# A change to a kernel

A Trainium2 kernel in Tile for eight cores. Each change is traced through the code before it is run; then its result is given, and at the end why.

## The inputs

From the reference program:

~~~python
kernel_name = 'mk_rec_standalone_d1_rec_r8_8570af'
_drawn_inputs = setup_float32
def setup_float32(seed: int=0):
    np.random.seed(seed)
    _w = jnp.asarray
    def _rec_inputs():
        import jax
        import jax.numpy as jnp
        _rk = jax.random.key(0)
        r_x = -0.000611745 + 1.00059 * jax.random.normal(jax.random.fold_in(_rk, 1), (512, 39, 32), jnp.float32)
        return r_x
    r_x = _rec_inputs()
    def _L0_rec_setup():
        import jax, jax.numpy as jnp
        import numpy as np
        LAYER_SIZE = [200, 200, 200]
        SPLIT_HALF = True
        key = jax.random.key(0)
        ks = jax.random.split(key, 8)
        B, F0, D = (256, 39, 32)
        field_nums = [F0]
        for i, s in enumerate(LAYER_SIZE):
            field_nums.append(s // 2 if SPLIT_HALF and i != len(LAYER_SIZE) - 1 else s)
        inp = {'x': jax.random.normal(ks[0], (B, F0, D), dtype=jnp.float32)}
        for i, s in enumerate(LAYER_SIZE):
            fan_in = field_nums[i] * F0
            scale = float(np.sqrt(6.0 / (fan_in + s)))
            inp[f'W{i}'] = jax.random.uniform(ks[1 + i], (fan_in, s), dtype=jnp.float32, minval=-scale, maxval=scale)
            inp[f'b{i}'] = jnp.zeros((s,), dtype=jnp.float32)
        return inp
    _L0_rec_all = _L0_rec_setup()
    _L0_rec_in = {k: v for k, v in _L0_rec_all.items() if k in ('W0', 'W1', 'W2', 'b0', 'b1', 'b2')}
    del _L0_rec_all
    return {'r_x': r_x, 'L0_rec_W0': _L0_rec_in['W0'], 'L0_rec_W1': _L0_rec_in['W1'], 'L0_rec_W2': _L0_rec_in['W2'], 'L0_rec_b0': _L0_rec_in['b0'], 'L0_rec_b1': _L0_rec_in['b1'], 'L0_rec_b2': _L0_rec_in['b2']}
def setup_float32(seed=0):
    import zlib
    import numpy as np
    out = dict(_drawn_inputs(seed))
    spreads = {'L0_rec_b0': (0.0, 0.1), 'L0_rec_b1': (0.0, 0.1), 'L0_rec_b2': (0.0, 0.1)}
    factors = {}
    for name, (base, spread) in spreads.items():
        noise = np.random.default_rng([zlib.crc32(name.encode()), seed]).standard_normal(out[name].shape)
        drawn = base * np.exp(spread * noise) if base else spread * noise
        out[name] = jnp.asarray(drawn.astype(out[name].dtype))
    for name, factor in factors.items():
        out[name] = (out[name] * factor).astype(out[name].dtype)
    return out
def setup_inputs():
    return {k: jnp.asarray(v).astype(jnp.bfloat16) for k, v in setup_float32(0).items()}
~~~

## The kernel

This version passes the check below.

~~~python
from contextlib import ExitStack
import ml_dtypes
import numpy as np
import concourse.bass as bass
from concourse import mybir
from concourse.masks import make_identity
BF = mybir.dt.bfloat16
F32 = mybir.dt.float32
MUL = mybir.AluOpType.mult
ADD = mybir.AluOpType.add
RELU = mybir.ActivationFunctionType.Relu
COPY = mybir.ActivationFunctionType.Copy
ET = mybir.EngineType
NB = 64
T = 512
NG = 4
F = 39
SUB = T // 128
NWARM = 12
LEAD = 10
NH = 5
def input_shard_spec():
    return {"r_x": (("core_a", "core_b", "hbm"), None, None)}
def l0_tables():
    lab = [c // 2 if c % 2 == 0 else 7 + c // 2 for c in range(13)]
    sel = np.zeros((117, 7, 117), np.float32)
    msk = np.zeros((117, 20), np.float32)
    for p in range(117):
        k, m = divmod(p, F)
        pi = lab[m % 13]
        for t in range(7):
            ina = t <= pi <= t + 6
            c = 2 * t if ina else (2 * t + 1 if t < 6 else 2 * pi + 1)
            sel[13 * k + c, t, p] = 1.0
            v = 0.5 if lab[c] == pi else 1.0
            if ina:
                msk[p, t] = v
            elif t < 6:
                msk[p, 7 + t] = v
            else:
                msk[p, 13 + pi] = v
    return sel.reshape(117, 7 * 117).astype(ml_dtypes.bfloat16), msk
def kernel(tc, ins, outs):
    nc = tc.nc
    x, out = ins["r_x"], outs[0]
    W = [ins["L0_rec_W0"], ins["L0_rec_W1"], ins["L0_rec_W2"]]
    B = [ins["L0_rec_b0"], ins["L0_rec_b1"], ins["L0_rec_b2"]]
    NT_ = NB * 32
    xd = nc.dram_tensor("xd", [40, NT_], BF)
    hd = [[nc.dram_tensor(f"hd{l}_{g}", [100, T], BF) for g in range(NG)] for l in range(2)]
    sel_np, msk_np = l0_tables()
    selc = nc.inline_tensor(sel_np, "selc")
    mskc = nc.inline_tensor(msk_np, "mskc")
    SP, AC, PL = nc.sync, nc.scalar, nc.gpsimd
    with ExitStack() as es:
        con = es.enter_context(tc.tile_pool(name="con", bufs=1))
        zp = es.enter_context(tc.tile_pool(name="zp", bufs=7))
        z0p = es.enter_context(tc.tile_pool(name="z0p", bufs=14))
        wk = es.enter_context(tc.tile_pool(name="wk", bufs=4))
        pa = es.enter_context(tc.tile_pool(name="pa", bufs=4, space=bass.MemoryType.PSUM))
        pt = es.enter_context(tc.tile_pool(name="pt", bufs=3, space=bass.MemoryType.PSUM))
        po = es.enter_context(tc.tile_pool(name="po", bufs=1, space=bass.MemoryType.PSUM))
        ident = con.tile([128, 128], BF, name="ident")
        ones4 = con.tile([128, 124], BF, name="ones4")
        sel = con.tile([117, 7 * 117], BF, name="sel")
        msk = con.tile([117, 20], F32, name="msk")
        XA = con.tile([117, NT_], BF, name="XA")
        X = con.tile([128, 10, NT_], BF, name="X")
        XR = con.tile([64, NT_], BF, name="XR")
        WN = con.tile([117, 13, 200], BF, name="WN")
        WT = con.tile([117, 13, 200], BF, name="WT")
        WE = con.tile([117, 6, 200], BF, name="WE")
        WG = con.tile([117, 7, 200], BF, name="WG")
        gscr = con.tile([1, 1], BF, name="gscr")
        warm = con.tile([128, 256], BF, name="warm")
        W0 = con.tile([128, 7, 200], BF, name="W0")
        WL = [con.tile([128, 10, 3, 200], BF, name=f"WL{l}") for l in range(2)]
        WR = [con.tile([64, 200], BF, name=f"WR{l}") for l in range(2)]
        H = [con.tile([128, 3, T], BF, name=f"H{i}") for i in range(NH)]
        H9 = [con.tile([128, 3, T], BF, name=f"H9_{i}") for i in range(NH)]
        HR = [con.tile([64, T], BF, name=f"HR{i}") for i in range(NH)]
        zb = [con.tile([128, T], BF, name=f"zb{g}") for g in range(NG)]
        osum = po.tile([64, 400], F32, name="osum")
        es.enter_context(tc.manual_schedule(engines={ET.PE, ET.DVE, ET.Activation, ET.SP, ET.Pool}))
        def load_xa(g, eng):
            for mm in range(3):
                eng.dma_start(XA[F * mm:F * mm + F, g * T:(g + 1) * T].rearrange("m (b d) -> m b d", d=32),
                              x[g * T // 32:(g + 1) * T // 32].rearrange("b m d -> m b d"))
        w0 = W[0].rearrange("(m k c) o -> k m c o", k=3, c=13)
        w0t = W[0].rearrange("(k c m) o -> k m c o", k=3, c=13)
        CH = ((0, 6), (6, 13))
        def load_wn(eng):
            for k in range(3):
                eng.dma_start(WN[F * k:F * k + F, :, :].rearrange("m c o -> m (c o)"),
                              w0[k].rearrange("m c o -> m (c o)"))
        def load_wt(ch, eng):
            c0, c1 = CH[ch]
            for k in range(3):
                eng.dma_start(WT[F * k:F * k + F, c0:c1, :], w0t[k, :, c0:c1, :])
        load_xa(0, SP)
        AC.dma_start(sel[:], selc[:, :])
        load_wn(SP)
        AC.dma_start(msk[:], mskc[:, :])
        nc.vector.memset(warm[:], 1.0)
        for g in range(NG):
            nc.vector.memset(zb[g][96:128, :], 1.0)
        junk = wk.tile([128, 1], BF, name="junk")
        nc.scalar.activation(junk[:], warm[:, 0:1], COPY)
        wps = pt.tile([128, T], F32, name="ps", tag="tp")
        for i in range(NWARM):
            nc.tensor.matmul(wps[:, 0:256], warm[:, 0:128], warm[:], start=True, stop=True)
        make_identity(nc, ident[:])
        PL.memset(ones4[:], 0.0)
        for c in range(4):
            PL.memset(ones4[32 * c:32 * c + 32, 60 + c:61 + c], 1.0)
        load_wt(0, SP)
        load_xa(1, SP)
        load_wt(1, SP)
        SP.dma_start(xd[0:F, :].rearrange("m (b d) -> m b d", d=32), x.rearrange("b m d -> m b d"))
        SP.dma_start(W0[117:118, 0, :], B[0].rearrange("(a o) -> a o", a=1))
        for k in range(3):
            SP.dma_start(XA[F * k:F * k + F, 2 * T:], xd[0:F, 2 * T:])
        PL.memset(XR[32:64, :], 1.0)
        for i in range(NH):
            PL.memset(HR[i][32:64, :], 1.0)
        def bc(ap, n, reps):
            return ap.rearrange("c (o t) -> o c t", o=1).to_broadcast([n, ap.shape[0], ap.shape[1]])
        def rep(ap, n):
            return ap.rearrange("c (o t) -> c o t", o=1).to_broadcast([ap.shape[0], n, ap.shape[1]])
        def load_X(t0, t1, eng):
            for g in range(4):
                eng.dma_start(X[32 * g:32 * g + 32, 0:9, t0:t1], bc(xd[g:36:4, t0:t1], 32, 9))
            eng.dma_start(X[0:96, 9, t0:t1], rep(xd[36:39, t0:t1], 32))
            eng.dma_start(X[96:128, 9, t0:t1], xd[0:32, t0:t1])
            eng.dma_start(XR[0:39, t0:t1], xd[0:F, t0:t1])
            eng.dma_start(XR[39:60, t0:t1],
                          xd[32:39, t0:t1].rearrange("c (o t) -> o c t", o=1).to_broadcast([3, 7, t1 - t0]))
        def load_W(l, eng, step):
            w = W[l + 1]
            for j0 in range(0, 9, step):
                for g in range(4):
                    eng.dma_start(
                        WL[l][32 * g:32 * g + 32, j0:j0 + step, :, :],
                        w.rearrange("(m n) o -> m n o", n=100)[4 * j0 + g:4 * (j0 + step):4, 0:96, :]
                        .rearrange("j (q i) o -> q j (i o)", i=3))
            eng.dma_start(
                WL[l][0:96, 9, :, :],
                w.rearrange("(m n) o -> m n o", n=100)[36:39, 0:96, :].rearrange("m (q i) o -> m q (i o)", i=3))
            eng.dma_start(
                WL[l][96:128, 9, :, :],
                w.rearrange("(m n) o -> m n o", n=100)[0:32, 96:99, :].rearrange("m i o -> m (i o)"))
            eng.dma_start(WR[l][0:39, :], w.rearrange("(m n) o -> m n o", n=100)[:, 99, :])
            eng.dma_start(WR[l][39:60, :], w.rearrange("(m n) o -> n m o", n=100)[96:99, 32:39, :])
            eng.dma_start(WR[l][60:61, :], B[l + 1].rearrange("(a o) -> a o", a=1))
        load_X(0, T, SP)
        load_W(0, SP, 9)
        def gate(ap):
            PL.tensor_copy(gscr[:], ap)
        after = {(0, 0): lambda: load_X(T, 2 * T, PL), (0, 3): lambda: load_W(1, PL, 9),
                 (1, 0): lambda: load_X(2 * T, 3 * T, PL), (1, 1): lambda: load_X(3 * T, 4 * T, PL)}
        first = [True]
        def accs():
            return [pa.tile([128, 2, 200], F32, name="acc", tag="acc") for _ in range(SUB // 2)]
        def mm4(acc, ztile, K, wap, k, nk):
            for s in range(SUB):
                nc.tensor.matmul(
                    acc[s // 2][:, s % 2, :], ztile[0:K, s * 128:(s + 1) * 128], wap,
                    start=(k == 0 and s % 2 == 0), stop=(k == nk - 1), skip_group_check=True)
        hcnt = [0]
        hcur = {}
        def relu(l, g, acc):
            rr = []
            for a in range(SUB // 2):
                r = wk.tile([128, 2, 200], BF, name="r", tag="r")
                nc.scalar.activation(r[:], acc[a][:], RELU)
                rr.append(r)
            return rr
        def finish(l, g, rr, last):
            if l < 2:
                tp = pt.tile([128, T], BF, name="tp", tag="tp")
                for s in range(SUB):
                    nc.tensor.transpose(tp[0:100, s * 128:(s + 1) * 128], rr[s // 2][:, s % 2, 0:100], ident[:])
                ht = wk.tile([128, T], BF, name="ht", tag="ht")
                nc.scalar.activation(ht[0:100, :], tp[0:100, :], COPY)
                h = hd[l][g]
                SP.dma_start(h[:, :], ht[0:100, :])
            lo, w = (100, 100) if l < 2 else (0, 200)
            for s in range(SUB):
                gs = g * SUB + s
                nc.tensor.matmul(
                    osum[:, 100 * l:100 * l + w], ones4[:, 60 - 4 * gs:124 - 4 * gs],
                    rr[s // 2][:, s % 2, lo:200], start=first[0], stop=(last and s == SUB - 1),
                    skip_group_check=True)
                first[0] = False
            if l < 2:
                b = hcnt[0] % NH
                hcnt[0] += 1
                for r in range(4):
                    SP.dma_start(H[b][32 * r:32 * r + 32, :, :], h[0:96, :].rearrange("(q i) t -> q i t", i=3))
                SP.dma_start(H9[b][96:128, :, :], bc(h[96:99, :], 32, 3))
                SP.dma_start(HR[b][0:39, :], h[99:100, :].to_broadcast([39, T]))
                SP.dma_start(HR[b][39:60, :], rep(h[96:99, :], 7))
                hcur[(l, g)] = b
                if (l, g) in after:
                    gate(rr[0][0:1, 0, 0:1])
                    after[(l, g)]()
        def z_sel(n):
            g, t = divmod(n, 7)
            ps = pt.tile([128, T], F32, name="ps", tag="tp")
            xa = XA[0:117, g * T:(g + 1) * T]
            nc.tensor.matmul(ps[0:117, :], sel[:, 117 * t:117 * t + 117], XA[0:117, g * T:(g + 1) * T],
                             start=True, stop=True)
            z = zb[g] if t == 0 else z0p.tile([128, T], BF, name="z0", tag="z0")
            if n % 2 == 1:
                xb = wk.tile([128, T], BF, name="xb", tag="xb")
                nc.scalar.activation(xb[0:117, :], ps[0:117, :], COPY)
                nc.vector.tensor_tensor(z[0:117, :], xa, xb[0:117, :], MUL)
            else:
                nc.vector.tensor_tensor(z[0:117, :], xa, ps[0:117, :], MUL)
            return z
        def fold_add(ch):
            c0, c1 = CH[ch]
            nc.vector.tensor_tensor(WN[:, c0:c1, :], WN[:, c0:c1, :], WT[:, c0:c1, :], ADD)
        def fold_scale(ch):
            for t in range(3 * ch, 3 * ch + 3):
                nc.scalar.activation(WE[:, t, :], WN[:, 2 * t, :], COPY, scale=msk[:, t:t + 1])
        def fold_comb(ch):
            for t in range(3 * ch, 3 * ch + 3):
                nc.vector.scalar_tensor_tensor(
                    W0[0:117, t, :], WN[:, 2 * t + 1, :], msk[:, 7 + t:8 + t], WE[:, t, :], MUL, ADD)
        def fold6():
            nc.scalar.activation(WG[:, 6, :], WN[:, 12, :], COPY, scale=msk[:, 6:7])
            PL.tensor_tensor(
                WG[:, 0:6, :], WN[:, 1:12:2, :],
                msk[:, 13:19].rearrange("p (c o) -> p c o", o=1).to_broadcast([117, 6, 200]), MUL)
        def fold6_sum():
            nc.vector.tensor_tensor(WG[:, 0:3, :], WG[:, 0:3, :], WG[:, 3:6, :], ADD)
            nc.vector.tensor_tensor(WG[:, 1:3, :], WG[:, 1:3, :], WG[:, 0:7:6, :], ADD)
            nc.vector.tensor_tensor(W0[0:117, 6, :], WG[:, 1, :], WG[:, 2, :], ADD)
        pend = [None]
        def flush():
            if pend[0] is not None:
                finish(*pend[0])
                pend[0] = None
        def layer(l, g):
            acc = accs()
            t0 = g * T
            b = hcur[(l - 1, g)]
            for j in range(10):
                z = zp.tile([128, 3, T], BF, name="z", tag="z")
                for p0, p1, hh in ((0, 128, H),) if j < 9 else ((0, 96, H), (96, 128, H9)):
                    nc.vector.tensor_tensor(
                        z[p0:p1], X[p0:p1, j:j + 1, t0:t0 + T].to_broadcast([p1 - p0, 3, T]), hh[b][p0:p1], MUL)
                for i in range(3):
                    mm4(acc, z[:, i, :], 128, WL[l - 1][:, j, i, :], 3 * j + i, 31)
                if j == 0:
                    flush()
            z = z0p.tile([128, T], BF, name="z0", tag="z0")
            nc.vector.tensor_tensor(z[0:61, :], XR[0:61, t0:t0 + T], HR[b][0:61, :], MUL)
            mm4(acc, z, 61, WR[l - 1][0:61, :], 30, 31)
            pend[0] = (l, g, relu(l, g, acc), l == 2 and g == NG - 1)
        zs = []
        def more(k):
            for _ in range(k):
                if len(zs) < 28:
                    zs.append(z_sel(len(zs)))
        more(5)
        fold_add(0)
        more(1)
        fold_scale(0)
        more(1)
        fold_comb(0)
        more(3)
        fold_add(1)
        more(1)
        fold_scale(1)
        fold6()
        mo = [(0, 0), (0, 1), (0, 2), (1, 0), (1, 1), (1, 2)] + [(g, c) for g in range(2) for c in range(3, 7)]
        mo += [(g, c) for g in range(2, 4) for c in range(7)]
        acc = {}
        for n, (g, c) in enumerate(mo):
            if c == 0:
                acc[g] = accs()
            K = 118 if c == 0 else 117
            mm4(acc[g], zs[7 * g + c], K, W0[0:K, c, :], c, 7)
            more(1)
            if n == 0:
                fold_comb(1)
            if n == 3:
                fold6_sum()
            if (g, c) in ((1, 5), (2, 2), (3, 2)):
                flush()
            if c == 6:
                pend[0] = (0, g, relu(0, g, acc[g]), False)
        order = [(1, 0), (1, 1), (2, 0), (1, 2), (2, 1), (1, 3), (2, 2), (2, 3)]
        for l, g in order:
            layer(l, g)
        flush()
        mine = con.tile([64, 400], BF, name="mine")
        every = con.tile([64, 8, 400], BF, name="every")
        nc.vector.tensor_copy(mine[:], osum[:])
        with tc.collective(replica_groups=[list(range(8))], shared_outs=[every[:]], sems=1) as cc:
            (recv,) = cc.sems
            inc = cc.remote_dma_broadcast_einops(every[:], mine[:], remote_sem=recv, repeat="R p f -> S p R f")
            cc.wait_inc(recv, inc, acquire=[every[:]])
        SP.dma_start(out.rearrange("(r p) f -> p r f", r=8), every[:])
~~~

## The check

Each version is built for the chip and then run in the instruction-level simulator with its race detector on. The run must end, and the outputs must be finite and agree with the reference within bounds. A version can fail by a data race, a semaphore race, a deadlock, NaN or inf, wrong values, a read of memory that it has not written, or a refusal by the build. The simulator fills memory that was never written with NaN and refuses most reads of bytes that still belong to an earlier tile. Tile gives a tile its slot at its first write; tiles of one tag take their slots in the order in which the code first writes them, while other ready work may be reordered; a deadlock over slots is found when the kernel is built.

## Change 1, to the kernel above

~~~diff
--- before.py
+++ after.py
@@ -98,7 +98,8 @@
             for k in range(3):
                 eng.dma_start(WT[F * k:F * k + F, c0:c1, :], w0t[k, :, c0:c1, :])
         load_xa(0, SP)
-        AC.dma_start(sel[:], selc[:, :])
+        AC.dma_start(sel[:, 0:234], selc[:, 0:234])
+        AC.dma_start(sel[:, 234:], selc[:, 234:])
         load_wn(SP)
         AC.dma_start(msk[:], mskc[:, :])
         nc.vector.memset(warm[:], 1.0)
@@ -121,8 +122,7 @@
         for k in range(3):
             SP.dma_start(XA[F * k:F * k + F, 2 * T:], xd[0:F, 2 * T:])
         PL.memset(XR[32:64, :], 1.0)
-        for i in range(NH):
-            PL.memset(HR[i][32:64, :], 1.0)
+        PL.memset(HR[0][32:64, :], 1.0)
         def bc(ap, n, reps):
             return ap.rearrange("c (o t) -> o c t", o=1).to_broadcast([n, ap.shape[0], ap.shape[1]])
         def rep(ap, n):
@@ -156,8 +156,8 @@
         load_W(0, SP, 9)
         def gate(ap):
             PL.tensor_copy(gscr[:], ap)
-        after = {(0, 0): lambda: load_X(T, 2 * T, PL), (0, 3): lambda: load_W(1, PL, 9),
-                 (1, 0): lambda: load_X(2 * T, 3 * T, PL), (1, 1): lambda: load_X(3 * T, 4 * T, PL)}
+        after = {(0, 2): lambda: load_X(T, 2 * T, PL), (1, 0): lambda: load_W(1, PL, 9),
+                 (1, 1): lambda: load_X(2 * T, 3 * T, PL), (2, 0): lambda: load_X(3 * T, 4 * T, PL)}
         first = [True]
         def accs():
             return [pa.tile([128, 2, 200], F32, name="acc", tag="acc") for _ in range(SUB // 2)]
@@ -184,6 +184,9 @@
                 nc.scalar.activation(ht[0:100, :], tp[0:100, :], COPY)
                 h = hd[l][g]
                 SP.dma_start(h[:, :], ht[0:100, :])
+            if (l, g) in after:
+                gate(rr[0][0:1, 0, 0:1])
+                after[(l, g)]()
             lo, w = (100, 100) if l < 2 else (0, 200)
             for s in range(SUB):
                 gs = g * SUB + s
@@ -201,9 +204,6 @@
                 SP.dma_start(HR[b][0:39, :], h[99:100, :].to_broadcast([39, T]))
                 SP.dma_start(HR[b][39:60, :], rep(h[96:99, :], 7))
                 hcur[(l, g)] = b
-                if (l, g) in after:
-                    gate(rr[0][0:1, 0, 0:1])
-                    after[(l, g)]()
         def z_sel(n):
             g, t = divmod(n, 7)
             ps = pt.tile([128, T], F32, name="ps", tag="tp")
@@ -211,7 +211,9 @@
             nc.tensor.matmul(ps[0:117, :], sel[:, 117 * t:117 * t + 117], XA[0:117, g * T:(g + 1) * T],
                              start=True, stop=True)
             z = zb[g] if t == 0 else z0p.tile([128, T], BF, name="z0", tag="z0")
-            if n % 2 == 1:
+            if n % 4 == 2:
+                PL.tensor_tensor(z[0:117, :], xa, ps[0:117, :], MUL)
+            elif n % 2 == 1:
                 xb = wk.tile([128, T], BF, name="xb", tag="xb")
                 nc.scalar.activation(xb[0:117, :], ps[0:117, :], COPY)
                 nc.vector.tensor_tensor(z[0:117, :], xa, xb[0:117, :], MUL)
@@ -275,6 +277,8 @@
         more(1)
         fold_scale(1)
         fold6()
+        for i in range(1, NH):
+            PL.memset(HR[i][32:64, :], 1.0)
         mo = [(0, 0), (0, 1), (0, 2), (1, 0), (1, 1), (1, 2)] + [(g, c) for g in range(2) for c in range(3, 7)]
         mo += [(g, c) for g in range(2, 4) for c in range(7)]
         acc = {}
~~~

### Trace

1. The hunks in order.
   - Hunk 1 splits the `sel` load into columns 0:234 and 234:819, both on the Activation queue.
   - Hunk 2 keeps only the `HR[0][32:64, :]` memset at its early place on Pool.
   - Hunk 3 rekeys `after`: (0,2) loads X columns T to 2T, (1,0) loads W for layer 2, (1,1) loads X 2T to 3T, (2,0) loads X 3T to 4T.
   - Hunks 4 and 5 move the gate and its loads in `finish` from after the H loads to just after the `hd` store, outside the second `if l < 2`.
   - Hunk 6 makes `z_sel` with `n % 4 == 2` issue `PL.tensor_tensor(z[0:117, :], xa, ps[0:117, :], MUL)`; `ps` comes from pool `pt`.
   - Hunk 7 puts the memsets of HR[1] to HR[4] after `fold6()`.

2. Split `sel`. 7 * 117 = 819 columns; 0:234 and 234:819 cover all of them, with equal widths on both sides. Matmul t reads columns 117t to 117t+117; t = 1 ends at 234, t = 2 starts at 234, so no matmul straddles the cut. The two destinations are disjoint, and Tile tracks each read against its writer. Nothing is left unwritten.

3. HR memsets. Does each memset still come before the DMA into the same rows? `SP.dma_start(HR[b][0:39, :], ...)` and `HR[b][39:60, :]` overlap rows 32:60 of the memset, so the memset must come first to not destroy data. In the code the new loop stands after `fold6()` and before the `mo` loop. The first `finish` is reached by `flush()` at (1,5) in `mo`, with `hcnt[0]` 0, so b = 0; b = 1 follows at (2,2). All are written in the code after the memsets, so the order holds by dependency. The start partition 32 with 32 partitions is unchanged.

4. Order of loads against layer reads. The order is (1,0), (1,1), (2,0), (1,2), (2,1), (1,3), (2,2), (2,3). `layer(l, g)` flushes the previous group at j = 0, after its own first z and matmuls.
   - The `mo` loop flushes (0,0) at (1,5), (0,1) at (2,2), (0,2) at (3,2). Group 0 ends at mo index 9, where c = 6 for g = 0; (1,5) is index 12, so `pend` is set by then.
   - At (3,2), `finish(0,2)` issues `load_X(T, 2T)`. `layer(1,1)` reads X columns T:2T later. Written first.
   - `layer(1,0)` at j = 0 flushes (0,3); that key is gone, so nothing is loaded.
   - `layer(1,1)` at j = 0 flushes (1,0): `load_W(1, PL, 9)`, which writes WL[1] and WR[1].
   - `layer(2,0)` at j = 0 reads `WL[1][:, 0, 0, :]`; that load was emitted in the previous layer. It also reads `hcur[(1,0)]`, set in the same flush. It then flushes (1,1): `load_X(2T, 3T)`.
   - `layer(1,2)` reads X columns 2T:3T from j = 0 on: written one layer earlier. Its flush of (2,0) issues `load_X(3T, 4T)`.

5. Does (2,0) reach the gate? The block now stands outside the `l < 2` guard, so l = 2 enters it: `gate(rr[0][0:1, 0, 0:1])` with rr from `relu(2, 0, acc)`. Then `layer(2,1)` uses t0 = T, loaded already. `layer(1,3)` uses 3T:4T, loaded two layers before. Every X region has a writer ahead of its first reader, and each key is in `order`. The keys' loads do not depend on `h`, so moving them above `hd` reads changes no data.

6. Gate: `PL.tensor_copy(gscr[:], ap)` with ap in `r` (pool `wk`, SBUF, BF). Legal for Pool. It is one more reader of slot `r`; there are 4 bufs and 2 tiles per group, and in the code the gate comes before the transposed group's `osum` matmuls. Does it hold a slot too long? Pool runs the gate after earlier Pool DMA issues, which wait on nothing that this group makes. No cycle appears.

7. The Pool multiply. `ps = pt.tile([128, T], F32, name="ps", tag="tp")`, with `pt` opened with `space=bass.MemoryType.PSUM`. For n = 2, `z_sel(2)` from `more(5)` runs `PL.tensor_tensor(z[0:117, :], xa, ps[0:117, :], MUL)`. PL is `nc.gpsimd`. Operands: z is `z0p`, SBUF, BF; xa is XA, SBUF, BF; `ps[0:117, :]` is PSUM, F32.

8. Is a PSUM input open to Pool? The Trainium skill's PSUM page states that GpSimd can neither read nor write PSUM, with zero ports, and that an operation with a PSUM operand on it fails the compiler back end's verifier. Does some line route this elsewhere? `PL` is a fixed engine, not `nc.any`, so there is no rerouting. Does the branch run? n takes 0 to 27, and n % 4 == 2 holds for n = 2, 6, 10, 14, 18, 22, 26: seven instructions, all in straight-line Python. n = 2 has t = 2, so z is a `z0p` tile; n = 14 has t = 0, so z is `zb[2]`. In all seven the second input is `ps`. The odd branch shows the contrast: it copies `ps` to `xb` in SBUF on Activation first, though VectorE consumes that. The Pool branch has no such copy.

9. Remaining places. `fold6` already uses Pool `tensor_tensor` with SBUF operands WG, WN, msk, so the opcode is fine on Pool; only the memory is at fault. `n % 4 == 2` is tested before `n % 2 == 1`, and n % 4 == 2 is even, so the odd branch still takes the same n. `z0p` keeps 14 slots and one write per tile. No shape differs.

10. Weighing. The moved loads and memsets all close on their writers. The PSUM operand on Pool is illegal in every schedule and is met while the kernel is being built, before any instruction is simulated. The forecast is a refusal by the build over the `z_sel` multiply at n = 2.

Verdict before the run: the build refuses it (chance of passing: 2 in 100).

### Result

The version was refused by the build.

~~~text
ValueError: I-238 (InstTensorTensor): ins[1], tensor 'ps_235', is in PSUM, which the Pool engine (nc.gpsimd) cannot read or write, and the compiler refuses it. Issue this instruction on nc.vector or nc.scalar, or give it a tensor in SBUF
~~~

## Trying a fix

Steps 7 and 8 found this fault: `ins[1]`, tensor 'ps_235', is the PSUM operand of the Pool multiply in `z_sel`. This repair gives Pool an SBUF copy, so Activation fills `xb` first; the seven multiplies stay on Pool. `gate` and `fold6` take only SBUF operands.

~~~diff
--- before.py
+++ after.py
@@ -213,5 +213,7 @@
             z = zb[g] if t == 0 else z0p.tile([128, T], BF, name="z0", tag="z0")
             if n % 4 == 2:
-                PL.tensor_tensor(z[0:117, :], xa, ps[0:117, :], MUL)
+                xb = wk.tile([128, T], BF, name="xb", tag="xb")
+                nc.scalar.activation(xb[0:117, :], ps[0:117, :], COPY)
+                PL.tensor_tensor(z[0:117, :], xa, xb[0:117, :], MUL)
             elif n % 2 == 1:
                 xb = wk.tile([128, T], BF, name="xb", tag="xb")
~~~

All three operands of the Pool multiply now lie in SBUF, and `xb` has the bf16 rounding that the odd branch already uses. Tag `xb` keeps its 4 slots, so space is unchanged, but 21 tiles rather than 14 pass through them. Each reader stands in the code before the slot's next writer, so no wait cycle appears. The remaining risk is a fault in the moved loads or memsets that the refusal hid, which steps 3 to 6 make unlikely. Chance of passing: 92 in 100.

The patched version passed the check.

The pass confirms that the PSUM operand was all that made the check fail; the patched version was not run on a chip. The patch cures the fault for the check and keeps all seven multiplies on Pool. It gives up the direct read: Activation makes seven more copies, and Pool waits for each. `nc.vector.tensor_copy` could fill `xb` instead. No run tested the moved loads or memsets alone.

## Why change 1 failed

The deciding rule is that GpSimd can neither read nor write PSUM. It comes from the Trainium skill's PSUM page, and the build enforces it. Before the change, `z_sel` read `ps` only through `nc.vector.tensor_tensor` or `nc.scalar.activation(xb[0:117, :], ps[0:117, :], COPY)`, both on engines that may access PSUM.

On a chip. The build refuses this version, so no program exists and nothing reaches a chip.

The trace in hindsight. The forecast of a refusal was right. Steps 7 and 8 decided it, and their count of seven instructions, n = 2 to 26 in steps of 4, holds on a recount. The `mo` indices in step 4 also recount correctly, 9 for the end of group 0 and 12 for (1,5). One clause of step 5 is false: it says that each key of `after` is in `order`, but (0,2) is not. That key is reached by the `flush()` at (3,2) in the `mo` loop, as step 4 says, so the conclusion about the X loads stands. The refusal itself says nothing on the moved memsets, the rekeyed loads or the gate for (2,0). The patched version keeps all of those and passed, which settles those doubts as far as that simulator run goes.

To carry over. When a change moves any instruction to `nc.gpsimd`, trace each input and the output back to its tile pool and check that none comes from a PSUM pool. Where one does, keep the instruction on an engine that can access PSUM, or give GpSimd an SBUF tile: VectorE or ScalarE then copies an input into SBUF before it, or an output into PSUM after it.
